# A change to a kernel

A Trainium2 kernel in Tile for eight cores. Each change is traced through the code before it is run; then its result is given, and at the end why.

## The inputs

From the reference program:

~~~python
kernel_name = 'mk_audio_tower_d1_tok_audfeat768_r4_43c7cb'
~~~

The reference program's inputs, by name, type and shape, before any split over the cores:

~~~text
x: bfloat16 [64, 256, 192]
L0_tok_gamma: bfloat16 [192]
L0_tok_beta: bfloat16 [192]
L0_tok_w: bfloat16 [192]
L0_tok_b: bfloat16 [1]
L0_attn_w_key: bfloat16 [512, 192]
L0_attn_w_value: bfloat16 [512, 192]
L0_attn_w_query: bfloat16 [512, 192]
L0_attn_w_gate: bfloat16 [8, 192]
L0_attn_w_out: bfloat16 [192, 512]
L0_ffn_gate_w: bfloat16 [192, 16]
L0_ffn_gate_b: bfloat16 [16]
L0_ffn_bias: bfloat16 [16]
L0_ffn_Wu: bfloat16 [16, 192, 128]
L0_ffn_bu: bfloat16 [16, 128]
L0_ffn_Wg: bfloat16 [16, 192, 128]
L0_ffn_bg: bfloat16 [16, 128]
L0_ffn_Wd: bfloat16 [16, 128, 192]
L0_ffn_bd: bfloat16 [16, 192]
L0_ffn_sWu: bfloat16 [192, 128]
L0_ffn_sbu: bfloat16 [128]
L0_ffn_sWg: bfloat16 [192, 128]
L0_ffn_sbg: bfloat16 [128]
L0_ffn_sWd: bfloat16 [128, 192]
L0_ffn_sbd: bfloat16 [192]
~~~

## The kernel

This version passes the check below. Parts that the changes do not touch are left out, as marked.

~~~python
import contextlib
import ml_dtypes
import numpy as np
import concourse.bass as bass
import concourse.tile as tile
from concourse import mybir
F32 = mybir.dt.float32
I32 = mybir.dt.int32
BF = mybir.dt.bfloat16
ALU = mybir.AluOpType
ACTF = mybir.ActivationFunctionType
AX = mybir.AxisListType
PE = mybir.EngineType.PE
SP = mybir.EngineType.SP
DVE = mybir.EngineType.DVE
ACT = mybir.EngineType.Activation
POOL = mybir.EngineType.Pool
NB, D, S = 8, 192, 179
NH, E, HID = 8, 16, 128
DECAY = 0.95
EPS = 1e-5
TINY = -1e-30
NC_ = 6
QC = 4 * S
LAST = S - 160
TN = [128] * 5 + [4 * LAST]
NG = 6
HALF = 7
def input_shard_spec():
    return {}
def _consts():
    p = np.arange(128)
    s = p % 32
    t32 = np.tile(np.arange(32), 4)
    t19 = np.tile(np.arange(LAST), 4)
    hi = np.zeros((128, D))
    hi[np.arange(64), 128 + np.arange(64)] = 1
    hi[64 + np.arange(64), np.arange(64)] = 1
    mask = np.zeros((128, 204))
    mask[:, :128] = np.where(t32[None, :] > s[:, None], DECAY ** t32[None, :], 0.0)
    mask[:, 128:] = np.where(t19[None, :] > s[:, None], DECAY ** t19[None, :], 0.0)
    j = np.arange(256)
    thr = [np.where(j[None, :] < (128 * t + p)[:, None], TINY, 0.0) for t in range(2)]
    hb = [("eye", np.eye(128)), ("thr0", thr[0]), ("thr1", thr[1]),
          ("iota", np.broadcast_to(np.arange(D)[None, :], (128, D)))]
    h2 = [("ihi", hi), ("d32", np.broadcast_to(DECAY ** t32[None, :], (128, 128))),
          ("d19", np.broadcast_to(DECAY ** t19[None, :], (128, 4 * LAST)))]
    f = [("mask", mask), ("cg", np.stack([DECAY ** (-0.5 * (32.0 * c + s + 1.0)) for c in range(NC_)], 1))]
    out = []
    for group, dt in ((hb, ml_dtypes.bfloat16), (h2, ml_dtypes.bfloat16), (f, np.float32)):
        off, cols = {}, 0
        for name, a in group:
            off[name] = (cols, cols + a.shape[1])
            cols += a.shape[1]
        out.append((np.concatenate([a for _, a in group], 1).astype(dt), off))
    code = np.ascontiguousarray(np.broadcast_to((15 - np.arange(E, dtype=np.int32))[None, :], (128, E)))
    return out, code
def kernel(tc: tile.TileContext, ins: dict, outs: list) -> None:
    nc = tc.nc
    V = nc.vector
    A = nc.scalar
    G = nc.gpsimd
    T = nc.tensor
# ... lines 64 to 68 left out
    c2_d = nc.inline_tensor(c2, name="c2_d")
    c3_d = nc.inline_tensor(c3, name="c3_d")
    code_d = nc.inline_tensor(code, name="code_d")
    wt_d = nc.dram_tensor("wt_d", [NG, E, 256], BF)
    with contextlib.ExitStack() as es:
        P1 = es.enter_context(tc.sbuf_pool(name="p1", bufs=1))
        W2 = es.enter_context(tc.sbuf_pool(name="w2", bufs=2))
        W3 = es.enter_context(tc.sbuf_pool(name="w3", bufs=3))
        W6 = es.enter_context(tc.sbuf_pool(name="w6", bufs=12))
        W5 = es.enter_context(tc.sbuf_pool(name="w5", bufs=5))
        W7 = es.enter_context(tc.sbuf_pool(name="w7", bufs=7))
        W4 = es.enter_context(tc.sbuf_pool(name="w4", bufs=4))
        PS = es.enter_context(tc.psum_pool(name="ps", bufs=1))
        def ps(tag, bufs, shape=(128, 512), dt=F32):
            return PS.tile(list(shape), dt, tag=tag, bufs=bufs, name=tag)
        def misc(shape=(128, 512), dt=F32):
            return ps("misc", 3, shape, dt)
        def ubank(shape=(128, 512), dt=F32):
            return ps("u", 2, shape, dt)
        def gbank(shape=(128, 512), dt=F32):
            return ps("g", 2, shape, dt)
        def ybank(shape=(128, 2, D), dt=F32):
            return ps("y", 1, shape, dt)
        x0 = P1.tile([128, 1, 2, 2 * D], BF, name="x0")
        xs = P1.tile([128, NB, 2, 2 * D], BF, name="xs")
        k1 = P1.tile([128, c1.shape[1]], BF, name="k1")
        k2 = P1.tile([128, c2.shape[1]], BF, name="k2")
        k3 = P1.tile([128, c3.shape[1]], F32, name="k3")
        cod = P1.tile([128, E], I32, name="cod")
        C1 = lambda n: k1[:, o1[n][0]:o1[n][1]]
        C2 = lambda n: k2[:, o2[n][0]:o2[n][1]]
        C3 = lambda n: k3[:, o3[n][0]:o3[n][1]]
        eye = C1("eye")
        gb_ = P1.tile([128, 3, D], BF, name="gb_")
        tb = P1.tile([128, 1], BF, name="tb")
        wk = P1.tile([128, 4, 256], BF, name="wk")
        wv = P1.tile([128, 4, 256], BF, name="wv")
        wq = P1.tile([128, 4, D], BF, name="wq")
        wo = P1.tile([128, 2, 512], BF, name="wo")
        wgr = P1.tile([8, 256], BF, name="wgr")
        NE = E + 1
        wul = P1.tile([128, NE, HID], BF, name="wul")
        wgl = P1.tile([128, NE, HID], BF, name="wgl")
        whi = P1.tile([128, NE, HID], BF, name="whi")
        wd = P1.tile([128, NE, D], BF, name="wd")
        brow = P1.tile([64, HID], BF, name="brow")
        bdt = P1.tile([128, D], BF, name="bdt")
        gwl = P1.tile([128, 2, E], BF, name="gwl")
        gbb = P1.tile([128, 2, E], BF, name="gbb")
        gbr = P1.tile([128, E], BF, name="gbr")
        ones = P1.tile([128, 128], BF, name="ones")
        wz = P1.tile([128, 256], BF, name="wz")
        mhalf = P1.tile([128, 2], F32, name="mhalf")
        dmy = P1.tile([128, 1], F32, name="dmy")
        lnT0 = P1.tile([128, 2, D], BF, name="lnT0")
        KV = P1.tile([128, NC_, 2, 2, 256], BF, name="KV")
        order = es.enter_context(contextlib.ExitStack())
        order.enter_context(tc.manual_schedule(engines={PE, DVE, ACT, POOL, SP}))
        V.memset(dmy[:], 0.0)
        V.memset(wgr[:], 0.0)
        V.memset(bdt[:], 0.0)
        V.memset(gwl[:], 0.0)
        V.memset(brow[:], 0.0)
        G.memset(ones[:], 1.0)
        G.memset(gbr[:], 0.0)
        V.memset(lnT0[:, :, S:D], 0.0)
        G.memset(wz[:], 0.0)
        G.memset(mhalf[:], -0.5)
        G.memset(wk[:, :, D:256], 0.0)
        G.memset(wv[:, :, D:256], 0.0)
        G.memset(KV[:, :, :, 0, D:256], 0.0)
        wbfs = [P1.tile([128, 2, 128], BF, name="wbf%d" % i) for i in range(3)]
        for t_ in wbfs:
            G.memset(t_[:], 0.0)
            G.memset(t_[:, :, 16:17], 1.0)
        def bcast(nm, n=D):
            return ins[nm].unsqueeze(0).to_broadcast([128, n])
        q = nc.sync
        a_ = nc.scalar
        a_.dma_start(out=x0[:, 0, :, D:2 * D], in_=x[0].rearrange("(t p) d -> p t d", t=2))
# ... lines 149 to 152 left out
        A.activation(out=dmy[:], in_=dmy[:], func=ACTF.Silu)
        q.dma_start(out=k1[:], in_=c1_d[:, :])
        pid = nc.sync.partition_id()
        def load_x(b):
            q.dma_start(out=xs[:, b:b + 2, :, D:2 * D].rearrange("p b t d -> p (b t) d"),
                        in_=x[bass.ds(pid * NB + b, 2)].rearrange("b (t p) d -> p (b t) d", t=2))
        q.dma_start(out=wgr[:, 0:D], in_=ins["L0_attn_w_gate"][:, :])
        load_x(0)
        q.dma_start(out=wk[:, :, 0:D], in_=ins["L0_attn_w_key"].rearrange("(a p) d -> p a d", p=128))
        q.dma_start(out=wv[:, :, 0:D], in_=ins["L0_attn_w_value"].rearrange("(a p) d -> p a d", p=128))
        load_x(2)
        q.dma_start(out=wq[:], in_=ins["L0_attn_w_query"].rearrange("(a p) d -> p a d", p=128))
# ... lines 165 to 169 left out
        load_x(6)
        q.dma_start(out=gwl[:, 0], in_=ins["L0_ffn_gate_w"][0:128])
        q.dma_start(out=gwl[0:64, 1], in_=ins["L0_ffn_gate_w"][128:192])
        q.dma_start(out=gbr[0:1], in_=ins["L0_ffn_gate_b"].unsqueeze(0))
        q.dma_start(out=gbb[:, 1], in_=bcast("L0_ffn_bias", E))
# ... lines 175 to 178 left out
        q.dma_start(out=brow[48:49], in_=ins["L0_ffn_sbg"].unsqueeze(0))
        q.dma_start(out=bdt[0:16], in_=ins["L0_ffn_bd"][:, :])
        q.dma_start(out=bdt[16:17], in_=ins["L0_ffn_sbd"].unsqueeze(0))
        q.dma_start(out=wul[:, E], in_=ins["L0_ffn_sWu"][0:128])
        q.dma_start(out=wgl[:, E], in_=ins["L0_ffn_sWg"][0:128])
# ... lines 184 to 192 left out
        gw = P1.tile([128, D], F32, name="gw")
        cst = P1.tile([128, 1], F32, name="cst")
        nsg = P1.tile([128, 1], F32, name="nsg")
        junk0 = P1.tile([128, D], F32, name="junk0")
        eyef = P1.tile([128, 128], F32, name="eyef")
        def lnpart(xt, b, t):
            return xt[:, b, t, 0:D]
        def xpart(xt, b, t):
            return xt[:, b, t, D:2 * D]
        def blk3(xt, b, t, k):
            return xt[:, b, t, 128 * k:128 * k + 128]
        class Stats:
            def __init__(self, xt, b0, nb, nm):
                n2 = nb * 2
                self.xt, self.b0, self.nm = xt, b0, nm
                self.st = P1.tile([128, n2, 6], F32, name=nm + "st")
                self.mv = P1.tile([128, n2, 2], F32, name=nm + "mv")
                self.dc = P1.tile([128, n2], F32, name=nm + "dc")
                self.rs = P1.tile([128, n2], F32, name=nm + "rs")
                self.nmr = P1.tile([128, n2], F32, name=nm + "nmr")
                self.s1 = P1.tile([128, n2], F32, name=nm + "s1")
                self.sc = P1.tile([128, n2], F32, name=nm + "sc")
                self.rk = P1.tile([128, n2], F32, name=nm + "rk")
                self.oh = P1.tile([128, nb, 2, D], BF, name=nm + "oh")
                self.sb = {}
            def bn(self, b):
                for t in range(2):
                    V.bn_stats(out=self.st[:, 2 * b + t], in_=xpart(self.xt, self.b0 + b, t))
            def ag(self, b):
                c2 = slice(2 * b, 2 * b + 2)
                for t in range(2):
                    V.bn_aggr(out=self.mv[:, 2 * b + t], in_=self.st[:, 2 * b + t])
                V.tensor_scalar(out=self.rs[:, c2], in0=self.mv[:, c2, 1], scalar1=EPS, scalar2=None, op0=ALU.add)
                G.tensor_tensor(out=self.rs[:, c2], in0=self.rs[:, c2], in1=mhalf[:], op=ALU.pow)
            def dots(self, b, eng):
                for t in range(2):
                    i = 2 * b + t
                    j = W2.tile([128, D], BF, name="junk")
                    eng.scalar_tensor_tensor(out=j[:], in0=xpart(self.xt, self.b0 + b, t), scalar=self.mv[:, i, 0:1],
                                             in1=gw[:], op0=ALU.subtract, op1=ALU.mult, accum_out=self.dc[:, i:i + 1])
            def pmul(self, b):
                self.pm = W5.tile([128, 2, D], F32, name="h1")
                G.tensor_tensor(out=self.pm[:], in0=self.xt[:, self.b0 + b, :, D:2 * D],
                                in1=gw[:].unsqueeze(1).to_broadcast([128, 2, D]), op=ALU.mult)
            def pacc(self, b):
                for t in range(2):
                    i = 2 * b + t
                    j = W2.tile([128, D], BF, name="junk")
                    A.activation(out=j[:], in_=self.pm[:, t], func=ACTF.Copy, accum_out=self.dc[:, i:i + 1])
            def score(self, b, raw=False):
                c2 = slice(2 * b, 2 * b + 2)
                if raw:
                    V.scalar_tensor_tensor(out=self.dc[:, c2], in0=self.mv[:, c2, 0], scalar=nsg[:], in1=self.dc[:, c2],
                                           op0=ALU.mult, op1=ALU.add)
                V.tensor_tensor(out=self.s1[:, c2], in0=self.dc[:, c2], in1=self.rs[:, c2], op=ALU.mult)
                V.scalar_tensor_tensor(out=self.nmr[:, c2], in0=self.mv[:, c2, 0], scalar=-1.0, in1=self.rs[:, c2],
                                       op0=ALU.mult, op1=ALU.mult)
                V.tensor_scalar(out=self.sc[:, c2], in0=self.s1[:, c2], scalar1=cst[:], scalar2=None, op0=ALU.add)
            def pe(self, b):
                sb = self.sb[b] = misc((128, 256))
                for t in range(2):
                    i = b * 2 + t
                    T.matmul(sb[:, t * 128:(t + 1) * 128], lhsT=self.sc[:, i:i + 1].to_broadcast([128, 128]),
                             rhs=eyef[:], start=(t == 0), stop=True, skip_group_check=True)
            def ln(self, b, eng=None):
                for t in range(2):
                    i = b * 2 + t
                    o_, i_ = lnpart(self.xt, self.b0 + b, t), xpart(self.xt, self.b0 + b, t)
                    if eng is None:
                        A.activation(out=o_, in_=i_, func=ACTF.Identity, scale=self.rs[:, i:i + 1],
                                     bias=self.nmr[:, i:i + 1])
                    else:
                        eng.tensor_scalar(out=o_, in0=i_, scalar1=self.rs[:, i:i + 1], scalar2=self.nmr[:, i:i + 1],
                                          op0=ALU.mult, op1=ALU.add)
            def rank(self, b):
                for t in range(2):
                    i = b * 2 + t
                    j = W2.tile([128, 256], BF, name="junk2")
                    V.scalar_tensor_tensor(out=j[:], in0=self.sb[b][:], scalar=self.sc[:, i:i + 1], in1=C1("thr%d" % t),
                                           op0=ALU.subtract, op1=ALU.is_gt, accum_out=self.rk[:, i:i + 1])
            def hot(self, b, eng):
                for t in range(2):
                    i = b * 2 + t
                    eng.tensor_scalar(out=self.oh[:, b, t], in0=C1("iota"), scalar1=self.rk[:, i:i + 1], scalar2=None,
                                      op0=ALU.is_equal)
        mps = ybank()
        pa2 = misc()
        def warm(n):
            for _ in range(n):
                T.matmul(pa2[:, 0:256], lhsT=wz[:, 0:128], rhs=wz[:], start=True, stop=True)
# ... lines 283 to 287 left out
        z.ag(0)
        V.tensor_copy(eyef[:], eye)
        wgT = misc((128, 16), BF)
        wgs = P1.tile([128, 16], BF, name="wgs")
        T.transpose(wgT[:, 0:8], wgr[:, 0:128], eye[0:8, 0:8])
        T.transpose(wgT[:, 8:16], wgr[:, 128:256], eye[0:8, 0:8])
        A.copy(wgs[:], wgT[:])
        wge = P1.tile([128, 16, 64], BF, name="wge")
        G.tensor_copy(wge[:], wgs[:].unsqueeze(2).to_broadcast([128, 16, 64]))
        V.tensor_tensor(out=gw[:], in0=gb_[:, 0], in1=gb_[:, 1], op=ALU.mult)
        z.dots(0, V)
        V.scalar_tensor_tensor(out=junk0[:], in0=gb_[:, 2], scalar=1.0, in1=gb_[:, 1], op0=ALU.mult, op1=ALU.mult,
                               accum_out=cst[:])
        V.tensor_tensor(out=cst[:], in0=cst[:], in1=tb[:], op=ALU.add)
        z.score(0)
        z.pe(0)
        z.ln(0, G)
        o.pmul(0)
        o.bn(0)
        z.rank(0)
        z.hot(0, V)
        o.ag(0)
        V.tensor_reduce(out=nsg[:], in_=gw[:], axis=AX.X, op=ALU.add, negate=True)
        wT = {}
        def turn(nm, w):
            t_ = ubank((128, 2, 512), BF)
            for a in range(4):
                T.transpose(t_[:, 0, a * 128:(a + 1) * 128], w[:, a, 0:128], eye)
                T.transpose(t_[:, 1, a * 128:(a + 1) * 128], w[:, a, 128:256], eye)
            wT[nm] = P1.tile([128, 2, 512], BF, name="wT" + nm)
            A.copy(wT[nm][:], t_[:])
        turn("k", wk)
        turn("v", wv)
        warm(3)
        tp = misc((128, 2, D))
        for blk in range(2):
            for t in range(2):
                T.matmul(tp[:, blk], lhsT=blk3(x0, 0, t, blk), rhs=z.oh[:, 0, t], start=(blk == 0 and t == 0),
                         stop=(t == 1), skip_group_check=True)
        V.tensor_copy(lnT0[:, :, 0:S], tp[:, :, 0:S])
        woT = P1.tile([128, 4, D], BF, name="woT")
        def turn_out(a2):
            t_ = misc((128, 2, 256), BF)
            for a in range(2):
                aa = a2 * 2 + a
                T.transpose(t_[:, a, 0:128], wo[:, 0, aa * 128:(aa + 1) * 128], eye)
                T.transpose(t_[:, a, 128:192], wo[0:64, 1, aa * 128:(aa + 1) * 128], eye[0:64, 0:64])
            A.activation(out=woT[:, 2 * a2:2 * a2 + 2], in_=t_[:, :, 0:D], func=ACTF.Copy, scale=0.05)
        kT0 = P1.tile([128, 4, D], BF, name="kT0")
        vT0 = P1.tile([128, 4, D], BF, name="vT0")
        def kv0(a):
            kv = ubank((128, 2, D))
            zz = gbank((128, D))
            for blk in range(2):
                T.matmul(zz[:], lhsT=wge[:, 8 * blk + 2 * a:8 * blk + 2 * a + 2].rearrange("p a c -> p (a c)"),
                         rhs=lnT0[:, blk], start=(blk == 0), stop=(blk == 1))
            for i, nm in enumerate("kv"):
                for blk in range(2):
                    T.matmul(kv[:, i], lhsT=wT[nm][:, blk, a * 128:(a + 1) * 128], rhs=lnT0[:, blk],
                             start=(i == 0 and blk == 0), stop=(blk == 1), skip_group_check=True)
            th = W2.tile([128, D], F32, name="th0")
            A.activation(out=th[:], in_=zz[:], func=ACTF.Tanh, scale=0.5)
            A.copy(kT0[:, a], kv[:, 0])
            return lambda: V.scalar_tensor_tensor(out=vT0[:, a], in0=th[:], scalar=1.0, in1=kv[:, 1], op0=ALU.add,
                                                  op1=ALU.mult)
        o.pacc(0)
# ... lines 354 to 392 left out
        bias = P1.tile([128, 64], F32, name="bias")
        bmin = P1.tile([128, 1], F32, name="bmin")
        bpos = P1.tile([128, E], F32, name="bpos")
        KT = P1.tile([128, NC_, 2, 2, 128], BF, name="KT")
        Mb = P1.tile([128, NC_, 2, D], BF, name="Mb")
        def chunk(c):
# ... lines 399 to 413 left out
            yield
            kt = (ubank, gbank, misc)[min(c, 2)]((128, 2, 2, 128), BF)
            for hb in range(2):
                for blk in range(2):
                    T.transpose(kt[:, hb, blk], KV[:, c, hb, 0, 128 * blk:128 * blk + 128], eye)
            if c < 2:
                yield
                A.activation(out=KT[:, c], in_=kt[:], func=ACTF.Copy, scale=float(DECAY ** (32 * c)))
                yield
            if c < NC_ - 1:
                for blk in range(2):
                    for hb in range(2):
                        T.matmul(mps[:, blk], lhsT=KV[:, c, hb, 0, 128 * blk:128 * blk + 128], rhs=KV[:, c, hb, 1, 0:D],
                                 start=(c == 0 and hb == 0 and blk == 0), stop=(hb == 1), skip_group_check=True)
            yield
            if c > 1:
# ... lines 430 to 434 left out
        for g_ in range(NG):
            xTs[g_] = P1.tile([128, 3, 256 if g_ % 3 < 2 else QC - 512], BF, name="xT%d" % g_)
            xDs[g_] = P1.tile([128, 2, 256 if g_ % 3 < 2 else QC - 512], BF, name="xD%d" % g_)
        def gather_mm(qd, pa, k, b4):
            oh = (o, w_)[qd].oh
            for t in range(2):
                T.matmul(pa[:].rearrange("p (c b s) -> p c b s", c=4, b=4)[:, :, b4],
                         lhsT=blk3(xs, qd * 4 + b4, t, k), rhs=oh[:, b4, t, 0:128].rearrange("p (c s) -> p c s", c=4),
                         start=(b4 == 0 and t == 0), stop=(t == 1), skip_group_check=True)
        def decayed(g_, lo):
            n = 256 - lo
            G.tensor_tensor(out=xDs[g_][:, :, lo:256].rearrange("p k (c s) -> p k c s", s=128),
                            in0=xTs[g_][:, 0:2, lo:256].rearrange("p k (c s) -> p k c s", s=128),
                            in1=C2("d32").unsqueeze(1).unsqueeze(1).to_broadcast([128, 2, n // 128, 128]), op=ALU.mult)
        def gather_last(qd, k):
            pb = misc((128, QC - 512))
            oh = (o, w_)[qd].oh
            for b4 in range(4):
                for (a0, n0, n1) in ((b4 * 32, 128, 160), (128 + b4 * LAST, 160, S)):
                    for t in range(2):
                        T.matmul(pb[:, a0:a0 + n1 - n0], lhsT=blk3(xs, qd * 4 + b4, t, k), rhs=oh[:, b4, t, n0:n1],
                                 start=(b4 == 0 and t == 0 and n0 == 128), stop=(t == 1), skip_group_check=True)
            yield
            A.copy(xTs[3 * qd + 2][:, k], pb[:])
            if k < 2:
                G.tensor_tensor(out=xDs[3 * qd + 2][:, k, 0:128], in0=xTs[3 * qd + 2][:, k, 0:128], in1=C2("d32"),
                                op=ALU.mult)
                G.tensor_tensor(out=xDs[3 * qd + 2][:, k, 128:], in0=xTs[3 * qd + 2][:, k, 128:], in1=C2("d19"),
                                op=ALU.mult)
            yield
        def gather1():
            for k in range(3):
                pa = misc()
                for b4 in range(4):
                    gather_mm(1, pa, k, b4)
                yield
                for h in range(2):
                    A.copy(xTs[3 + h][:, k], pa[:, 256 * h:256 * h + 256])
                if k == 2:
                    decayed(3, 128)
# ... lines 475 to 477 left out
            yield
        grp = {}
        late2 = []
        late = []
        left = []
        mq = []
        def mic(n):
            for _ in range(min(n, len(mq))):
                mq.pop(0)()
        def flush():
            while late:
                late.pop(0)()
        def front(gi):
            qd, g3 = divmod(gi, 3)
            xT, xD = xTs[gi], xDs[gi]
            ns = [TN[2 * g3], TN[2 * g3 + 1]]
            last = ns[1] != 128
            h1 = W5.tile([128, 2, D], F32, name="h1")
            xtT = W4.tile([128, 2, 256], BF, name="xtT")
            wbf = wbfs[gi % 3]
            mv2 = W2.tile([128, 2, 2], F32, name="mv2")
            st2 = W2.tile([128, 2, 6], F32, name="st2")
            rst = W2.tile([128, 2], F32, name="rst")
            xt = W2.tile([128, 2, 256], BF, name="xt")
            sp = misc((128, 2, 2, 128))
            for j in range(2):
                c = 2 * g3 + j
                for hb in range(2):
                    for blk in range(2):
                        T.matmul(sp[:, j, hb, 0:ns[j]], lhsT=KT[:, c, hb, blk], rhs=xT[:, blk, j * 128:j * 128 + ns[j]],
                                 start=(j == 0 and hb == 0 and blk == 0), stop=(blk == 1), skip_group_check=True)
            yield
            sT = W2.tile([128, 2, 2, 128], BF, name="sT")
            mk = C3("mask")
            if not last:
                V.tensor_tensor(out=sT[:].rearrange("p j h n -> p (j h) n"), in0=sp[:].rearrange("p j h n -> p (j h) n"),
                                in1=mk[:, 0:128].unsqueeze(1).to_broadcast([128, 4, 128]), op=ALU.mult)
            else:
                V.tensor_tensor(out=sT[:, 0], in0=sp[:, 0], in1=mk[:, 0:128].unsqueeze(1).to_broadcast([128, 2, 128]),
                                op=ALU.mult)
                V.tensor_tensor(out=sT[:, 1, :, 0:ns[1]], in0=sp[:, 1, :, 0:ns[1]],
                                in1=mk[:, 128:128 + ns[1]].unsqueeze(1).to_broadcast([128, 2, ns[1]]), op=ALU.mult)
            yield
            hp = misc((128, 2, D))
            for j in range(2):
                c, n = 2 * g3 + j, ns[j]
                cs = slice(j * 128, j * 128 + n)
                o_ = hp[0:n, j]
                mm = [(o_, xT[:, 1, cs], C2("ihi")), (hp[0:n, j, 0:128], xT[:, 0, cs], eye),
                      (hp[0:n, j, 64:192], xT[:, 2, cs], eye)]
                if c > 0:
                    mm += [(o_, xD[:, blk, cs], Mb[:, c, blk]) for blk in range(2)]
                mm += [(o_, sT[:, j, hb, 0:n], KV[:, c, hb, 1, 0:D]) for hb in range(2)]
                for i, (ot, l, r) in enumerate(mm):
                    T.matmul(ot, lhsT=l, rhs=r, start=(i == 0 and j == 0), stop=(i == len(mm) - 1), skip_group_check=True)
            yield
            if last:
                V.memset(mv2[:], 1.0)
                V.memset(h1[:, 1], 0.0)
            if last:
                A.copy(h1[:, 0], hp[:, 0])
                A.copy(h1[0:ns[1], 1], hp[0:ns[1], 1])
            else:
                A.copy(h1[:], hp[:])
            for j in range(2):
                V.bn_stats(out=st2[0:ns[j], j], in_=h1[0:ns[j], j])
            for j in range(2):
                V.bn_aggr(out=mv2[0:ns[j], j], in_=st2[0:ns[j], j])
            V.tensor_scalar(out=rst[:], in0=mv2[:, :, 1], scalar1=EPS, scalar2=None, op0=ALU.add)
            late2.append(lambda: G.tensor_tensor(out=rst[:], in0=rst[:], in1=mhalf[:], op=ALU.pow))
            if gi < 2:
# ... lines 549 to 551 left out
            nm2 = W2.tile([128, 2], F32, name="nm2")
            V.scalar_tensor_tensor(out=nm2[:], in0=mv2[:, :, 0], scalar=-1.0, in1=rst[:], op0=ALU.mult, op1=ALU.mult)
            if gi != 1:
                yield
                yield
            A.activation(out=xt[:, 0, 0:D], in_=h1[:, 0], func=ACTF.Identity, scale=rst[:, 0:1], bias=nm2[:, 0:1])
            if gi == 0:
                V.tensor_scalar(out=xt[:, 1, 0:D], in0=h1[:, 1], scalar1=rst[:, 1:2], scalar2=nm2[:, 1:2],
                                op0=ALU.mult, op1=ALU.add)
                V.tensor_copy(xt[:, 1, D:256], xt[:, 1, 128:D])
                A.copy(xt[:, 0, D:256], xt[:, 0, 128:D])
            else:
                A.activation(out=xt[:, 1, 0:D], in_=h1[:, 1], func=ACTF.Identity, scale=rst[:, 1:2], bias=nm2[:, 1:2])
                A.copy(xt[:, :, D:256], xt[:, :, 128:D])
            yield
            tp2 = misc((128, 2, 256), BF)
            for j in range(2):
                for blk in range(2):
                    T.transpose(tp2[:, blk, j * 128:(j + 1) * 128], xt[:, j, 128 * blk:128 * blk + 128], eye)
            yield
            A.copy(xtT[:], tp2[:])
            grp[gi] = dict(h1=h1, xtT=xtT, ns=ns, last=last)
            yield
            lgp = misc((128, 2, E))
            for j in range(2):
                for blk in range(2):
                    T.matmul(lgp[:, j], lhsT=xtT[:, blk, j * 128:(j + 1) * 128], rhs=gwl[:, blk],
                             start=(j == 0 and blk == 0), stop=False, skip_group_check=True)
                T.matmul(lgp[:, j], lhsT=ones[:], rhs=gbr[:], start=False, stop=True, skip_group_check=True)
            yield
            r3 = W2.tile([128, 2], F32, name="r3")
            V.tensor_reduce(out=r3[:], in_=lgp[:], axis=AX.X, op=ALU.max, negate=True)
            th = W2.tile([128, 2, E], F32, name="th")
            def tanh():
                for j in range(2):
                    A.activation(out=th[:, j], in_=lgp[:, j], func=ACTF.Tanh, bias=r3[:, j:j + 1])
            late.append(tanh)
            yield
            yield
            lg = W2.tile([128, 2, E], F32, name="lg")
            ex = W2.tile([128, 2, E], F32, name="ex")
            sm = W2.tile([128, 2], F32, name="sm")
            pr = W2.tile([128, 2, E], F32, name="pr")
            s_ = W2.tile([128, 2, E], F32, name="s_")
            gs = W2.tile([128, 2, 8], F32, name="gs")
            m8 = W2.tile([128, 2, 8], F32, name="m8")
            n8 = W2.tile([128, 2, 8], F32, name="n8")
            s2 = s_[:].rearrange("p t (g k) -> p t g k", k=2)
            crow = lambda n: cod[:, 16 - n:16].unsqueeze(1).to_broadcast([128, 2, n])
            def tagged(t_, n):
                V.scalar_tensor_tensor(out=t_[:].bitcast(I32), in0=t_[:].bitcast(I32), scalar=-16, in1=crow(n),
                                       op0=ALU.bitwise_and, op1=ALU.bitwise_or)
            def top(o_, i_):
                for j in range(2):
                    V.max(out=o_[:, j], in_=i_[:, j])
            done = gi
            mq.extend([
                lambda: V.tensor_scalar(out=lg[:], in0=th[:], scalar1=-1.0, scalar2=1.0, op0=ALU.mult, op1=ALU.add),
                lambda: V.reciprocal(lg[:], lg[:]),
                lambda: V.scalar_tensor_tensor(out=ex[:], in0=th[:], scalar=1.0, in1=lg[:], op0=ALU.add, op1=ALU.mult),
                lambda: V.tensor_reduce(out=sm[:], in_=ex[:], axis=AX.X, op=ALU.add),
                lambda: V.reciprocal(sm[:], sm[:]),
                lambda: V.scalar_tensor_tensor(out=pr[:], in0=ex[:], scalar=2.5,
                                               in1=sm[:].unsqueeze(2).to_broadcast([128, 2, E]),
                                               op0=ALU.mult, op1=ALU.mult),
                lambda: V.tensor_tensor(out=s_[:], in0=pr[:], in1=bpos[:].unsqueeze(1).to_broadcast([128, 2, E]),
                                        op=ALU.add),
                lambda: (V.tensor_tensor(out=gs[:], in0=s2[:, :, :, 0], in1=s2[:, :, :, 1], op=ALU.add),
                         tagged(s_, 16)),
                lambda: tagged(gs, 8),
# ... lines 622 to 630 left out
                mic(8)
            yield
            while done not in left:
                mic(1)
            wTt = W3.tile([128, 256], BF, name="wTt")
            wtp = misc((128, 2, 128), BF)
            for j in range(2):
                T.transpose(wtp[:, j], wbf[:, j], eye)
            yield
            A.copy(wTt[:], wtp[:].rearrange("p a b -> p (a b)"))
            wba = W2.tile([128, HALF, 256], BF, name="wba")
            wbb = W2.tile([128, E - HALF, 256], BF, name="wbb")
            nc.sync.dma_start(out=wt_d[gi], in_=wTt[0:E, :])
            grp[gi].update(wT=wTt, wb=lambda e, k: wba[:, e:e + k] if e < HALF else wbb[:, e - HALF:e - HALF + k])
            nc.sync.dma_start(out=wba[:], in_=wt_d[gi, 0:HALF].unsqueeze(0).to_broadcast([128, HALF, 256]))
            nc.sync.dma_start(out=wbb[:], in_=wt_d[gi, HALF:E].unsqueeze(0).to_broadcast([128, E - HALF, 256]))
            yield
        evs = [P1.tile([128, 8, 2 * D], BF, name="ev%d" % i) for i in range(NG - 1)]
        evl = [P1.tile([(128, 80)[i], 8, D], BF, name="evl%d" % i) for i in range(2)]
        cc = es.enter_context(tc.collective(replica_groups=[list(range(8))],
                                            shared_outs=[e_[:] for e_ in evs + evl], sems=NG + 1))
        PAIRS = [(E, 0)] + [(e, e + 1) for e in range(1, 15, 2)] + [(15,)]
        def up(gi, pair):
            d = grp[gi]
            xtT = d["xtT"]
            gn = sum(d["ns"])
            U = ubank((128, 2, 256))
            Gt = gbank((128, 2, 256))
            hi_first = gi * 9 + PAIRS.index(pair) & 1
            def lo():
                for i, e in enumerate(pair):
                    for ps_, w in ((U, wul), (Gt, wgl)):
                        T.matmul(ps_[:, i, 0:gn], lhsT=w[:, e], rhs=xtT[:, 0, 0:gn], start=not hi_first and i == 0,
                                 stop=bool(hi_first), skip_group_check=True)
            def hi():
                for i, e in enumerate(pair):
                    for ps_, r in ((U, 0), (Gt, 64)):
                        T.matmul(ps_[:, i, 0:gn], lhsT=whi[r:r + 64, e], rhs=xtT[r:r + 64, 1, 0:gn],
                                 start=bool(hi_first) and i == 0, stop=not hi_first, skip_group_check=True)
            for part in ((hi, lo) if hi_first else (lo, hi)):
                part()
            yield
            su = W3.tile([128, 2, 256], BF, name="su")
            act = W6.tile([128, 2, 256], BF, name="act")
            for i, e in enumerate(pair):
                A.activation(out=su[:, i, 0:gn], in_=U[:, i, 0:gn], func=ACTF.Silu, bias=bias[:, e:e + 1])
            for i, e in enumerate(pair):
                V.scalar_tensor_tensor(out=act[:, i, 0:gn], in0=Gt[:, i, 0:gn], scalar=bias[:, 32 + e:33 + e],
                                       in1=su[:, i, 0:gn], op0=ALU.add, op1=ALU.mult)
                mic(1)
            yield act
        def weigh(gi, pair, act, on_v):
            d = grp[gi]
            gn = sum(d["ns"])
            aw = W7.tile([128, 2, 256], BF, name="aw")
            i0 = 1 if pair[0] == E else 0
            e, k = pair[i0], len(pair) - i0
            wb = d["wb"](e, k)
            eng = V if on_v or gi == NG - 1 and 8 < pair[0] < E else G
            eng.tensor_tensor(out=aw[:, i0:i0 + k, 0:gn], in0=act[:, i0:i0 + k, 0:gn], in1=wb[:, :, 0:gn], op=ALU.mult)
            return [(e_, act[:, 0] if e_ == E else aw[:, i]) for i, e_ in enumerate(pair)]
        def down(gi, first, res, final):
            d = grp[gi]
            ns = d["ns"]
            if first:
                d["y"] = ybank()
                for j in range(2):
                    T.matmul(d["y"][0:ns[j], j], lhsT=d["wT"][:, j * 128:j * 128 + ns[j]], rhs=bdt[:], start=(j == 0),
                             stop=False, skip_group_check=True)
            y = d["y"]
            for e, a in res:
                for j in range(2):
                    T.matmul(y[0:ns[j], j], lhsT=a[:, j * 128:j * 128 + ns[j]], rhs=wd[:, e], start=False,
                             stop=final, skip_group_check=True)
        def finish(gi):
            d = grp[gi]
            y, ns = d["y"], d["ns"]
            d["yo"] = yo = [W2.tile([128, D], BF, name="yo%d" % j) for j in range(2)] if gi == NG - 1 else \
                W2.tile([128, 2, D], BF, name="yo")
            if d["last"]:
                V.memset(yo[1][:] if gi == NG - 1 else yo[:, 1], 0.0)
                for j in range(2):
                    V.tensor_tensor(out=yo[j][0:ns[j]] if gi == NG - 1 else yo[0:ns[j], j], in0=y[0:ns[j], j],
                                    in1=d["h1"][0:ns[j], j], op=ALU.add)
            else:
                V.tensor_tensor(out=yo[:], in0=y[:], in1=d["h1"][:], op=ALU.add)
        def send(gi):
            yo = grp[gi]["yo"]
            parts = [(evs[gi][:], yo[:].rearrange("p a d -> p (a d)"), gi)] if gi < NG - 1 else \
                [(evl[j][:], yo[j][0:(128, 80)[j]], gi + j) for j in range(2)]
            for ev, src, sm in parts:
                inc = cc.remote_dma_broadcast_einops(ev, src, remote_sem=cc.sems[sm], repeat="R p f -> S p R f")
                cc.wait_inc(cc.sems[sm], inc or 16, acquire=[ev])
        def store(gi):
            if gi < NG - 1:
                for _ in range((4, 3, 3, 2, 0)[gi]):
                    yield
            ns = grp[gi]["ns"]
            qd, g3 = divmod(gi, 3)
            for j in range(2):
                c = 2 * g3 + j
                n4 = ns[j] // 4
                for b4 in range(4):
                    q_ = nc.scalar if gi == NG - 1 and b4 % 2 else nc.sync
                    ev = evs[gi][b4 * n4:(b4 + 1) * n4, :, j * D:(j + 1) * D] if gi < NG - 1 else \
                        evl[j][b4 * n4:(b4 + 1) * n4]
                    q_.dma_start(out=out.rearrange("(r w) s d -> s w r d", r=8)[32 * c:32 * c + n4, qd * 4 + b4], in_=ev)
                    if b4 == 3:
                        yield
        def step(*gens):
            for g_ in gens:
                next(g_, None)
        ck = [chunk(c) for c in range(NC_)]
        F = [front(i) for i in range(NG)]
        warm(4)
        step(ck[0], ck[1], ck[0], ck[1])
        warm(2)
        o.pe(2)
# ... lines 749 to 759 left out
        def gathers(*bs):
            for b4 in bs:
                for k in range(3):
                    gather_mm(0, pas[k], k, b4)
        gathers(0, 1, 2)
        step(ck[0])
        w_.bn(0)
        gathers(3)
        V.tensor_copy(xTs[0][:, 0], pas[0][:, 0:256])
        A.copy(xTs[0][:, 1], pas[1][:, 0:256])
        V.tensor_copy(xTs[0][:, 2], pas[2][:, 0:256])
        decayed(0, 128)
        step(F[0])
        step(ck[0], ck[1])
        warm(4)
        A.copy(xTs[1][:, 1], pas[1][:, 256:512])
        step(ck[1])
        step(F[0])
# ... lines 778 to 792 left out
        V.tensor_scalar(out=gwl[:], in0=gwl[:], scalar1=0.5, scalar2=None, op0=ALU.mult)
        V.tensor_scalar(out=gbr[:], in0=gbr[:], scalar1=0.5, scalar2=None, op0=ALU.mult)
# ... lines 795 to 798 left out
        V.tensor_reduce(out=bmin[:], in_=gbb[:, 1], axis=AX.X, op=ALU.min)
        V.tensor_scalar(out=bpos[:], in0=gbb[:, 1], scalar1=bmin[:], scalar2=2.5, op0=ALU.subtract, op1=ALU.mult)
# ... lines 801 to 805 left out
        at = {}
        def plan(slot, gen, bank=True):
            at.setdefault(slot, []).append((gen, bank))
        def fn(a=None, b=None):
            if a:
                a()
            yield
            if b:
                b()
            yield
        def plan_front(i, slots):
            for sl, bank in zip(slots, (1, 1, 0, 1, 1, 0, 1) if i == 1 else (1, 1, 0, 0, 1, 1, 0, 1)):
                if sl is not None:
                    plan(sl, F[i], bank)
# ... lines 820 to 856 left out
            def rest():
                for g_, _ in todo:
                    step(g_)
                    step(g_)
            def downs():
                while (sl & 1 or gi >= NG) and pend_d and sl - pend_d[0][0] >= (2 if gi < NG else 0):
                    _, g_, p_, res = pend_d.pop(0)
                    down(g_, p_ == 0, res, p_ == 8)
                    if p_ == 8:
                        ends.append(g_)
                        if gi < NG:
                            break
# ... lines 869 to 906 left out
~~~

## The check

Each version is built for the chip and then run in the instruction-level simulator with its race detector on. The run must end, and the outputs must be finite and agree with the reference within bounds. A version can fail by a data race, a semaphore race, a deadlock, NaN or inf, wrong values, a read of memory that it has not written, or a refusal by the build. The simulator fills memory that was never written with NaN and refuses most reads of bytes that still belong to an earlier tile. Tile gives a tile its slot at its first write; tiles of one tag take their slots in the order in which the code first writes them, while other ready work may be reordered; a deadlock over slots is found when the kernel is built.

## Change 1, to the kernel above

~~~diff
--- before.py
+++ after.py
@@ -21,8 +21,8 @@
 EPS = 1e-5
 TINY = -1e-30
 NC_ = 6
-QC = 4 * S
-LAST = S - 160
+QC = 4 * 180
+LAST = 20
 TN = [128] * 5 + [4 * LAST]
 NG = 6
 HALF = 7
@@ -36,7 +36,7 @@
     hi = np.zeros((128, D))
     hi[np.arange(64), 128 + np.arange(64)] = 1
     hi[64 + np.arange(64), np.arange(64)] = 1
-    mask = np.zeros((128, 204))
+    mask = np.zeros((128, 128 + 4 * LAST))
     mask[:, :128] = np.where(t32[None, :] > s[:, None], DECAY ** t32[None, :], 0.0)
     mask[:, 128:] = np.where(t19[None, :] > s[:, None], DECAY ** t19[None, :], 0.0)
     j = np.arange(256)
@@ -77,6 +77,7 @@
         W6 = es.enter_context(tc.sbuf_pool(name="w6", bufs=12))
         W5 = es.enter_context(tc.sbuf_pool(name="w5", bufs=5))
         W7 = es.enter_context(tc.sbuf_pool(name="w7", bufs=7))
+        W6h = es.enter_context(tc.sbuf_pool(name="w6h", bufs=4))
         W4 = es.enter_context(tc.sbuf_pool(name="w4", bufs=4))
         PS = es.enter_context(tc.psum_pool(name="ps", bufs=1))
         def ps(tag, bufs, shape=(128, 512), dt=F32):
@@ -450,7 +451,7 @@
             pb = misc((128, QC - 512))
             oh = (o, w_)[qd].oh
             for b4 in range(4):
-                for (a0, n0, n1) in ((b4 * 32, 128, 160), (128 + b4 * LAST, 160, S)):
+                for (a0, n0, n1) in ((b4 * 32, 128, 160), (128 + b4 * LAST, 160, 160 + LAST)):
                     for t in range(2):
                         T.matmul(pb[:, a0:a0 + n1 - n0], lhsT=blk3(xs, qd * 4 + b4, t, k), rhs=oh[:, b4, t, n0:n1],
                                  start=(b4 == 0 and t == 0 and n0 == 128), stop=(t == 1), skip_group_check=True)
@@ -492,6 +493,8 @@
             xT, xD = xTs[gi], xDs[gi]
             ns = [TN[2 * g3], TN[2 * g3 + 1]]
             last = ns[1] != 128
+            off = sum(ns) // 2
+            h1p = W6h.tile([128, 2, D], F32, name="h1p")
             h1 = W5.tile([128, 2, D], F32, name="h1")
             xtT = W4.tile([128, 2, 256], BF, name="xtT")
             wbf = wbfs[gi % 3]
@@ -567,15 +570,24 @@
             tp2 = misc((128, 2, 256), BF)
             for j in range(2):
                 for blk in range(2):
-                    T.transpose(tp2[:, blk, j * 128:(j + 1) * 128], xt[:, j, 128 * blk:128 * blk + 128], eye)
-            yield
-            A.copy(xtT[:], tp2[:])
-            grp[gi] = dict(h1=h1, xtT=xtT, ns=ns, last=last)
+                    T.transpose(tp2[:, blk, 0:2 * off].rearrange("p (a b v) -> p b v a", a=2, b=4)
+                                [:, :, 16 * j:16 * j + ns[j] // 8], xt[0:ns[j], j, 128 * blk:128 * blk + 128],
+                                eye[0:ns[j], 0:ns[j]])
+            for j in range(2):
+                for b4 in range(4):
+                    n4 = ns[j] // 4
+                    p0 = b4 * off // 4 + 16 * j
+                    nc.sync.dma_start(out=h1p[p0:p0 + n4 // 2], in_=h1[b4 * n4:(b4 + 1) * n4, j])
+            yield
+            A.copy(xtT[:, :, 0:2 * off], tp2[:, :, 0:2 * off])
+            if last:
+                V.memset(xtT[:, :, 2 * off:off + 128], 0.0)
+            grp[gi] = dict(h1=h1p, xtT=xtT, ns=[off, off], last=last)
             yield
             lgp = misc((128, 2, E))
             for j in range(2):
                 for blk in range(2):
-                    T.matmul(lgp[:, j], lhsT=xtT[:, blk, j * 128:(j + 1) * 128], rhs=gwl[:, blk],
+                    T.matmul(lgp[:, j], lhsT=xtT[:, blk, j * off:j * off + 128], rhs=gwl[:, blk],
                              start=(j == 0 and blk == 0), stop=False, skip_group_check=True)
                 T.matmul(lgp[:, j], lhsT=ones[:], rhs=gbr[:], start=False, stop=True, skip_group_check=True)
             yield
@@ -637,7 +649,9 @@
             for j in range(2):
                 T.transpose(wtp[:, j], wbf[:, j], eye)
             yield
-            A.copy(wTt[:], wtp[:].rearrange("p a b -> p (a b)"))
+            A.copy(wTt[:, 0:2 * off].rearrange("p (a b) -> p a b", a=2), wtp[:, :, 0:off])
+            if last:
+                V.memset(wTt[:, 2 * off:], 0.0)
             wba = W2.tile([128, HALF, 256], BF, name="wba")
             wbb = W2.tile([128, E - HALF, 256], BF, name="wbb")
             nc.sync.dma_start(out=wt_d[gi], in_=wTt[0:E, :])
@@ -646,7 +660,7 @@
             nc.sync.dma_start(out=wbb[:], in_=wt_d[gi, HALF:E].unsqueeze(0).to_broadcast([128, E - HALF, 256]))
             yield
         evs = [P1.tile([128, 8, 2 * D], BF, name="ev%d" % i) for i in range(NG - 1)]
-        evl = [P1.tile([(128, 80)[i], 8, D], BF, name="evl%d" % i) for i in range(2)]
+        evl = [P1.tile([(64, 48)[i], 8, 2 * D], BF, name="evl%d" % i) for i in range(2)]
         cc = es.enter_context(tc.collective(replica_groups=[list(range(8))],
                                             shared_outs=[e_[:] for e_ in evs + evl], sems=NG + 1))
         PAIRS = [(E, 0)] + [(e, e + 1) for e in range(1, 15, 2)] + [(15,)]
@@ -695,29 +709,24 @@
             if first:
                 d["y"] = ybank()
                 for j in range(2):
-                    T.matmul(d["y"][0:ns[j], j], lhsT=d["wT"][:, j * 128:j * 128 + ns[j]], rhs=bdt[:], start=(j == 0),
+                    T.matmul(d["y"][0:ns[j], j], lhsT=d["wT"][:, j * ns[0]:(j + 1) * ns[0]], rhs=bdt[:], start=(j == 0),
                              stop=False, skip_group_check=True)
             y = d["y"]
             for e, a in res:
                 for j in range(2):
-                    T.matmul(y[0:ns[j], j], lhsT=a[:, j * 128:j * 128 + ns[j]], rhs=wd[:, e], start=False,
+                    T.matmul(y[0:ns[j], j], lhsT=a[:, j * ns[0]:(j + 1) * ns[0]], rhs=wd[:, e], start=False,
                              stop=final, skip_group_check=True)
         def finish(gi):
             d = grp[gi]
-            y, ns = d["y"], d["ns"]
-            d["yo"] = yo = [W2.tile([128, D], BF, name="yo%d" % j) for j in range(2)] if gi == NG - 1 else \
-                W2.tile([128, 2, D], BF, name="yo")
+            y, n = d["y"], d["ns"][0]
+            d["yo"] = yo = W2.tile([128, 2, D], BF, name="yo")
             if d["last"]:
-                V.memset(yo[1][:] if gi == NG - 1 else yo[:, 1], 0.0)
-                for j in range(2):
-                    V.tensor_tensor(out=yo[j][0:ns[j]] if gi == NG - 1 else yo[0:ns[j], j], in0=y[0:ns[j], j],
-                                    in1=d["h1"][0:ns[j], j], op=ALU.add)
-            else:
-                V.tensor_tensor(out=yo[:], in0=y[:], in1=d["h1"][:], op=ALU.add)
+                V.memset(yo[:], 0.0)
+            V.tensor_tensor(out=yo[0:n], in0=y[0:n], in1=d["h1"][0:n], op=ALU.add)
         def send(gi):
-            yo = grp[gi]["yo"]
-            parts = [(evs[gi][:], yo[:].rearrange("p a d -> p (a d)"), gi)] if gi < NG - 1 else \
-                [(evl[j][:], yo[j][0:(128, 80)[j]], gi + j) for j in range(2)]
+            yo = grp[gi]["yo"][:].rearrange("p a d -> p (a d)")
+            parts = [(evs[gi][:], yo, gi)] if gi < NG - 1 else \
+                [(evl[j][:], yo[64 * j:(64, 112)[j]], gi + j) for j in range(2)]
             for ev, src, sm in parts:
                 inc = cc.remote_dma_broadcast_einops(ev, src, remote_sem=cc.sems[sm], repeat="R p f -> S p R f")
                 cc.wait_inc(cc.sems[sm], inc or 16, acquire=[ev])
@@ -725,18 +734,24 @@
             if gi < NG - 1:
                 for _ in range((4, 3, 3, 2, 0)[gi]):
                     yield
-            ns = grp[gi]["ns"]
+            n4 = grp[gi]["ns"][0] // 4
             qd, g3 = divmod(gi, 3)
-            for j in range(2):
-                c = 2 * g3 + j
-                n4 = ns[j] // 4
-                for b4 in range(4):
-                    q_ = nc.scalar if gi == NG - 1 and b4 % 2 else nc.sync
-                    ev = evs[gi][b4 * n4:(b4 + 1) * n4, :, j * D:(j + 1) * D] if gi < NG - 1 else \
-                        evl[j][b4 * n4:(b4 + 1) * n4]
-                    q_.dma_start(out=out.rearrange("(r w) s d -> s w r d", r=8)[32 * c:32 * c + n4, qd * 4 + b4], in_=ev)
-                    if b4 == 3:
-                        yield
+            for b4 in range(4):
+                q_ = nc.scalar if gi == NG - 1 and b4 % 2 else nc.sync
+                m = min(n4, (S - 64 * g3) // 2)
+                p0 = b4 * n4
+                cuts = [(0, m, evs[gi], 0)] if gi < NG - 1 else \
+                    [(a, b, evl[k], -64 * k) for k, (a, b) in enumerate([(0, min(m, 64 - p0)), (max(0, 64 - p0), m)]) if a < b]
+                for a, b, ev, sh in cuts:
+                    q_.dma_start(out=out.rearrange("(r w) s d -> w r (s d)", r=8)
+                                 [qd * 4 + b4, :, (64 * g3 + 2 * a) * D:(64 * g3 + 2 * b) * D]
+                                 .rearrange("r (v f) -> v r f", f=2 * D), in_=ev[p0 + a + sh:p0 + b + sh])
+                if m < n4:
+                    ev, sh = (evs[gi], 0) if gi < NG - 1 else (evl[p0 + m > 63], (p0 + m > 63) * 64)
+                    q_.dma_start(out=out.rearrange("(r w) s d -> s w r d", r=8)[S - 1, qd * 4 + b4:qd * 4 + b4 + 1],
+                                 in_=ev[p0 + m - sh:p0 + m - sh + 1, :, 0:D])
+                if b4 & 1:
+                    yield
         def step(*gens):
             for g_ in gens:
                 next(g_, None)
~~~

### Trace

1. Diff hunks, in order.
- `QC = 4 * 180` and `LAST = 20`: the last chunk has 80 columns, `QC - 512` is 208, and `xT`/`xD`, `d19` and `t19` follow.
- `mask` becomes 208 columns wide.
- New pool `w6h`, 4 buffers.
- `gather_last` reads one-hot columns 160:180.
- `front`: `off`, and tile `h1p` (tag `h1p`).
- `front`: transposes into `tp2` (a `misc` bank) through a permuted pattern, eight SP DMAs from `h1` to `h1p`, new bounds on the `xtT` copy, a memset, and the `lgp` slices.
- `wTt` copy and memset use `off`.
- `evl` becomes [64 and 48, 8, 384].
- `down`, `finish`, `send`: two halves of `ns[0]` rows, and a single `yo` tag.
- `store`: paired rows, cuts over `evl`, and a last odd row.

2. Constants. `t19` has 4*20 = 80 entries and the mask slice 128:208 is 80 wide, so they agree. `C3("cg")` follows the offset table. Is one-hot column 179 defined? `oh` has 192 columns and `hot` fills all of them from `iota`, so column 179 selects the token of rank 179, which is finite. The mask keeps t > s, and row 179 is dropped by the store. Closed.

3. `gather_last`: b4 = 0 writes 0:32 and 128:148, and b4 = 3 writes 96:128 and 188:208. The tile has 208 columns, all of them written. The two multiplies split the copy at 128, with 80 columns against `d19`. Closed.

4. Row mapping. For gi = 0, `off` = 128 and `2*off` = 256, so a=2, b=4, v=32. With j=0 the pattern keeps v 0:16, giving 4*16*2 = 128 elements for 128 tokens. Token b*32+2v+a goes to column a*128+b*32+v. With j=1, v is 16:32. For gi = 2, `off` = 104 and v = 26; j=1 keeps 16:26, which is 80 elements, matching `eye[0:80,0:80]`. The intended indices agree.

5. Can the transpose write that pattern? `tp2` is BF and the innermost dimension is `a`, with step `off` elements, so the output is stepped. The Trainium skill's PSUM page says a PE transpose of 2-byte elements writes two slots as one 4-byte word, the second going into the other half of the first's word, so a stepped output lands elsewhere. For v=0, a=0 goes to column 0 and a=1 to column 1, not 128. By that rule columns 128:256 stay unwritten while `A.copy(xtT[:, :, 0:2 * off], ...)` reads them. This is a fault on the chip; whether the simulator or builder applies the rule is not shown. It stays open as a strong risk.

6. `h1p` DMAs. For gi=0, b4=3, j=1: p0 = 112, destination rows 112:128 as [16,2,192], source `h1[96:128, 1]` as [32,192], 6144 elements each. For gi=2, b4=3, j=1: p0 = 78+16 = 94, rows 94:104 from 60:80. Each destination partition takes two source rows in order, and both partition patterns are dim 0. The ranks differ; no printed check forbids it. All 104 rows are covered before `d["h1"][0:n]` is read, and Tile orders the DMA against the add.

7. Slots of `h1p`: four, for six groups. `h1p` of group 4 waits for `finish(0)`. `xtT` also has four slots and waits for the last `up` of group 0, slightly earlier. The plan slots are in left-out lines, so the order cannot be proved; the distance of four groups makes a cycle unlikely.

8. Gate and down. For the last group `xtT` is copied to 0:208 and memset at 208:232, and `lgp` reads 104:232 for j=1. All of that is written. `wTt` is written 0:208 and 208:256. `down` uses columns 0:104 and 104:208 into `y[0:104, j]`; `start` on j=0 clears the bank over the four quadrants, and j=1 then overwrites. Closed.

9. Send and store. `yo` is memset for a last group, then rows 0:104 are added; 64:112 is therefore written. In `store` for gi=5, n4=26 and m = min(26, 51//2) = 25. b4=2: p0=52, cuts (0,12) in `evl[0]` at 52:64 and (12,25) in `evl[1]` at 0:13; the odd row is p0+m=77, so `evl[1]` row 13. b4=3: p0=78, (0,25) in `evl[1]` at 14:39, odd row 39. Positions 128:178 plus 178 cover the output. For g3=0, m = 32 = n4. Closed.

10. Space. Does the growth fit? `evl` goes from 2*3072 to 2*6144 bytes per partition, because the smaller partition count saves nothing. `h1p` adds 4*1536 = 6144. Dropping `yo0`/`yo1` saves 1536. The net is about +10.8 KB, which is large enough to add up the printed tiles.

11. Bytes per partition, fixed tiles.
- `x0` 1536, `xs` 12288, `k1` 1664, `k2` 800, `k3` 856, `cod` 64, `gb_` 1152: 18360.
- `wk`, `wv`, `wq`, `wo`, `wgr`: 8192, giving 26552.
- `wul`, `wgl`, `whi` 13056 and `wd` 6528: 46136.
- `brow` to `lnT0`, about 2336, and `KV` 12288: 60760.
- `wbf` 1536; `gw`, `junk0`, `eyef` 2048: 64344.
- One-hots: `z` one batch, and `o`, `w_` four each by `oh[:, b4]`, 9*768 = 6912: 71256.
- `wge` 2048, `wT` for k and v 4096, `woT` 1536, `kT0`/`vT0` 3072: 82008.
- `KT` 6144, `Mb` 4608, `xT` 8640, `xD` 5760: 107160.
- `evs` 30720, `evl` 12288: 150168.

12. Rotating tiles.
- `h1` 7680, `xtT` 4096, `act` 12288, `aw` 7168: 181400.
- `su` 3072, `wTt` 1536, `wba` 7168, `wbb` 9216: 202392.
- `junk` 768, `junk2` 1024, `sT` 2048, `xt` 2048, `th0` 1536, `yo` 1536: 211352.
- `h1p` 6144: 217496, before the small gate and statistics tiles (roughly 3.5 KB) and anything in the left-out lines.

13. The limit. The Trainium skill's SBUF page gives 224 KiB active less 16 KiB of descriptor scratch, 208 KiB = 212992 bytes. The new sum exceeds it by 4504 bytes without small tiles. The same count for the earlier version is about 206.7 KB plus 3.5 KB, under 212992, which agrees with its having built. All pools are entered on `es` and live to the end, and every P1 tile has its own name, so nothing in the printed code overlaps in space.

14. Weighing. The allocation overflow comes at build, ahead of any simulated instruction, and holds on every schedule. The stepped 2-byte transpose output is the next fault. The forecast is a refusal by the build for lack of SBUF space; the remaining doubt is whether the builder's limit is exactly 208 KiB.

Verdict before the run: the build refuses it (chance of passing: 20 in 100).

### Result

The version was refused by the build.

~~~text
ValueError: Not enough space for pool "w6h" with 6 kb per partition, max_allocated=0 in MemoryType.SB. There was 1.6875 kb per partition left
Pool allocated at kernel.py:91
~~~

## Trying a fix

Step 13 found it: pool "w6h" needs 6 kb, the four `h1p` tiles, where 1.6875 kb is left; "w4", entered later, likely needs 4 kb more. The repair here cuts both growths, `h1p` and `evl`. Step 5's stepped transpose output is mended too.

~~~diff
--- before.py
+++ after.py
@@ -76,7 +76,6 @@
         W3 = es.enter_context(tc.sbuf_pool(name="w3", bufs=3))
         W6 = es.enter_context(tc.sbuf_pool(name="w6", bufs=12))
-        W5 = es.enter_context(tc.sbuf_pool(name="w5", bufs=5))
+        W5 = es.enter_context(tc.sbuf_pool(name="w5", bufs=6))
         W7 = es.enter_context(tc.sbuf_pool(name="w7", bufs=7))
-        W6h = es.enter_context(tc.sbuf_pool(name="w6h", bufs=4))
         W4 = es.enter_context(tc.sbuf_pool(name="w4", bufs=4))
         PS = es.enter_context(tc.psum_pool(name="ps", bufs=1))
@@ -495,5 +494,5 @@
             last = ns[1] != 128
             off = sum(ns) // 2
-            h1p = W6h.tile([128, 2, D], F32, name="h1p")
+            h1p = W5.tile([128, 2, D], F32, name="h1")
             h1 = W5.tile([128, 2, D], F32, name="h1")
             xtT = W4.tile([128, 2, 256], BF, name="xtT")
@@ -571,6 +570,5 @@
             for j in range(2):
                 for blk in range(2):
-                    T.transpose(tp2[:, blk, 0:2 * off].rearrange("p (a b v) -> p b v a", a=2, b=4)
-                                [:, :, 16 * j:16 * j + ns[j] // 8], xt[0:ns[j], j, 128 * blk:128 * blk + 128],
+                    T.transpose(tp2[:, blk, j * 128:j * 128 + ns[j]], xt[0:ns[j], j, 128 * blk:128 * blk + 128],
                                 eye[0:ns[j], 0:ns[j]])
             for j in range(2):
@@ -580,5 +578,9 @@
                     nc.sync.dma_start(out=h1p[p0:p0 + n4 // 2], in_=h1[b4 * n4:(b4 + 1) * n4, j])
             yield
-            A.copy(xtT[:, :, 0:2 * off], tp2[:, :, 0:2 * off])
+            for j in range(2):
+                for blk in range(2):
+                    A.copy(xtT[:, blk, 0:2 * off].rearrange("p (a b v) -> p b v a", a=2, b=4)
+                           [:, :, 16 * j:16 * j + ns[j] // 8],
+                           tp2[:, blk, j * 128:j * 128 + ns[j]].rearrange("p (b v a) -> p b v a", a=2, b=4))
             if last:
                 V.memset(xtT[:, :, 2 * off:off + 128], 0.0)
@@ -660,8 +662,7 @@
             nc.sync.dma_start(out=wbb[:], in_=wt_d[gi, HALF:E].unsqueeze(0).to_broadcast([128, E - HALF, 256]))
             yield
-        evs = [P1.tile([128, 8, 2 * D], BF, name="ev%d" % i) for i in range(NG - 1)]
-        evl = [P1.tile([(64, 48)[i], 8, 2 * D], BF, name="evl%d" % i) for i in range(2)]
+        evs = [P1.tile([128, 8, 2 * D], BF, name="ev%d" % i) for i in range(NG)]
         cc = es.enter_context(tc.collective(replica_groups=[list(range(8))],
-                                            shared_outs=[e_[:] for e_ in evs + evl], sems=NG + 1))
+                                            shared_outs=[e_[:] for e_ in evs], sems=NG))
         PAIRS = [(E, 0)] + [(e, e + 1) for e in range(1, 15, 2)] + [(15,)]
         def up(gi, pair):
@@ -726,6 +727,5 @@
         def send(gi):
             yo = grp[gi]["yo"][:].rearrange("p a d -> p (a d)")
-            parts = [(evs[gi][:], yo, gi)] if gi < NG - 1 else \
-                [(evl[j][:], yo[64 * j:(64, 112)[j]], gi + j) for j in range(2)]
+            parts = [(evs[gi][:], yo, gi)]
             for ev, src, sm in parts:
                 inc = cc.remote_dma_broadcast_einops(ev, src, remote_sem=cc.sems[sm], repeat="R p f -> S p R f")
@@ -741,14 +741,11 @@
                 m = min(n4, (S - 64 * g3) // 2)
                 p0 = b4 * n4
-                cuts = [(0, m, evs[gi], 0)] if gi < NG - 1 else \
-                    [(a, b, evl[k], -64 * k) for k, (a, b) in enumerate([(0, min(m, 64 - p0)), (max(0, 64 - p0), m)]) if a < b]
-                for a, b, ev, sh in cuts:
-                    q_.dma_start(out=out.rearrange("(r w) s d -> w r (s d)", r=8)
-                                 [qd * 4 + b4, :, (64 * g3 + 2 * a) * D:(64 * g3 + 2 * b) * D]
-                                 .rearrange("r (v f) -> v r f", f=2 * D), in_=ev[p0 + a + sh:p0 + b + sh])
+                ev = evs[gi]
+                q_.dma_start(out=out.rearrange("(r w) s d -> w r (s d)", r=8)
+                             [qd * 4 + b4, :, 64 * g3 * D:(64 * g3 + 2 * m) * D]
+                             .rearrange("r (v f) -> v r f", f=2 * D), in_=ev[p0:p0 + m])
                 if m < n4:
-                    ev, sh = (evs[gi], 0) if gi < NG - 1 else (evl[p0 + m > 63], (p0 + m > 63) * 64)
                     q_.dma_start(out=out.rearrange("(r w) s d -> s w r d", r=8)[S - 1, qd * 4 + b4:qd * 4 + b4 + 1],
-                                 in_=ev[p0 + m - sh:p0 + m - sh + 1, :, 0:D])
+                                 in_=ev[p0 + m:p0 + m + 1, :, 0:D])
                 if b4 & 1:
                     yield
~~~

Sharing tag `h1` with six slots costs 1536 bytes instead of 6144, and a sixth `ev` replaces two `evl` tiles, saving 6144: 10752 in all, against 8512 needed even with "w4" uncounted. At the DMAs only one pair `h1`/`h1p` overlaps, so one slot beyond the earlier five suffices. The transpose is dense again and ACT permutes. New risks are the four-dimensional copies, the SP DMAs' differing shapes, and left-out uses of `evl`. Chance of passing: 66 in 100.

The patched version passed the check.

The run confirms that the patched version fits and computes right values; it was not run on a chip. The patch cures the shortage and adds no order for its own sake. It gives up the last group's split send: one broadcast of 128 rows replaces two of 64 and 48 rows, and four ACT copies replace one. The dense transpose was not tested alone, and whether "w4" was already counted remains open. The claim that only one pair `h1`/`h1p` overlaps rests on plan slots in left-out lines; the run shows only that six slots suffice for this version.

## Why change 1 failed

The deciding rule is that every pool must find its full size, buffers times bytes per partition, in what is left of a partition; it comes from the builder's message. A tile's bytes are reserved on all 128 partitions, however few it has. The earlier kernel was protected by its size alone: it lacked about 10.8 KB of this growth, and its `h1` slots served both the front and `finish`.

On a chip. The build refuses this version, so no program exists and nothing reaches a chip.

The trace in hindsight. The forecast was right. Steps 10 to 13 decided it, and steps 10, 12 and 13 hold; their printed sum recounts to 217496 bytes, 4504 over 212992.

The one-hot sizes and the "roughly 3.5 KB" of small tiles rest partly on left-out lines. The message settles that space runs out, but not the exact limit: it names one pool and gives no total.

Step 5's second fault, the stepped 2-byte transpose output, was never simulated, because the build stopped first. The patched version writes dense transposes and regroups in `A.copy`, so its pass does not show whether the simulator applies that rule.

Step 7's doubt rested on unseen plan slots. In the patched version `h1` and `h1p` share six slots, and it builds and runs; that does not prove four separate `h1p` slots safe.

To carry over. When a change adds a multi-buffered tile and widens others in a nearly full SBUF, add up bytes per partition, counting buffers and ignoring reduced partition counts, and compare the growth with what is freed.
